# A change to a kernel

A Trainium2 kernel in raw Bass. Each change is traced through the code before it is run; then its result is given, and at the end why.

## The reference

~~~python
import numpy as np
import jax
import jax.numpy as jnp
def _softmax(x, axis=-1):
    return jax.nn.softmax(x, axis=axis)
def _gelu(x):
    return jax.nn.gelu(x, approximate=True)
def _silu(x):
    return jax.nn.silu(x)
def _sigmoid(x):
    return jax.nn.sigmoid(x)
def _layernorm(x, axis=-1, eps=1e-05):
    m = jnp.mean(x, axis=axis, keepdims=True)
    v = jnp.var(x, axis=axis, keepdims=True)
    return (x - m) / jnp.sqrt(v + eps)
def _scatter_add(tgt, idx, src, axis=0):
    return tgt.at[idx].add(src)
def _segment_sum(src, seg, n):
    return jax.ops.segment_sum(src, seg, n)
kernel_name = 'mk_adj_resnorm_d2_adj_r2_c2de1d'
def setup_inputs(seed: int=0):
    np.random.seed(seed)
    _w = jnp.asarray
    def _rec_inputs():
        import jax
        import jax.numpy as jnp
        _gk = jax.random.key(seed)
        x = 7.22e-05 + 1 * jax.random.normal(jax.random.fold_in(_gk, 1), (128, 64, 512), jnp.float32)
        _a = jax.random.bernoulli(jax.random.fold_in(_gk, 2), 0.0625, (64, 64))
        _a = jnp.logical_or(_a, jnp.swapaxes(_a, -1, -2))
        _a = jnp.logical_or(_a, jnp.eye(64, dtype=bool))
        _af = _a.astype(jnp.float32)
        adj = _af
        return (x, adj)
    x, adj = _rec_inputs()
    def _L0_gnn_setup():
        import jax, jax.numpy as jnp
        import numpy as np
        EPS = 1e-08
        def _row_stochastic_causal(A, causal_mask):
            A = A * causal_mask
            deg = jnp.maximum(A.sum(axis=-1, keepdims=True), EPS)
            return A / deg
        key = jax.random.key(seed)
        k = jax.random.split(key, 5)
        B, N, D = (4, 1024, 512)
        s = 1.0 / np.sqrt(D)
        h = jax.random.normal(k[0], (B, N, D), dtype=jnp.float32)
        W_lang = jax.random.normal(k[1], (D, D), dtype=jnp.float32) * s
        W_grav = jax.random.normal(k[2], (D, D), dtype=jnp.float32) * s
        W_V = jax.random.normal(k[3], (D, D), dtype=jnp.float32) * s
        W_O = jax.random.normal(k[4], (D, D), dtype=jnp.float32) * s
        causal_mask = jnp.tril(jnp.ones((N, N), dtype=jnp.float32))
        gate_logit = jnp.zeros((), jnp.float32)
        log_sigma = jnp.zeros((), jnp.float32)
        return {'h': h, 'causal_mask': causal_mask, 'W_lang': W_lang, 'W_grav': W_grav, 'W_V': W_V, 'W_O': W_O, 'gate_logit': gate_logit, 'log_sigma': log_sigma}
    _L0_gnn_all = _L0_gnn_setup()
    _L0_gnn_in = {k: v for k, v in _L0_gnn_all.items() if k in ('W_lang', 'W_grav', 'W_V', 'W_O', 'gate_logit', 'log_sigma')}
    del _L0_gnn_all
    def _L1_gnn_setup():
        import jax, jax.numpy as jnp
        import numpy as np
        DIM = 199
        K_HOP = 3
        def _khop_support(n, k):
            A = np.eye(n, dtype=np.float64)
            idx = np.arange(n)
            A[idx, (idx + 1) % n] = 1.0
            A[(idx + 1) % n, idx] = 1.0
            S = np.linalg.matrix_power(A, k)
            return (S > 0).astype(np.float32)
        key = jax.random.key(seed)
        kx, kk = jax.random.split(key)
        batch, n, f = (128, DIM, 512)
        x = jax.random.normal(kx, (batch, n, f), dtype=jnp.float32)
        support = jnp.asarray(_khop_support(n, K_HOP))
        limit = float(np.sqrt(6.0 / (n + n)))
        kernel = jax.random.uniform(kk, (n, n), minval=-limit, maxval=limit, dtype=jnp.float32)
        bias = jnp.zeros((f,), dtype=jnp.float32)
        return {'x': x, 'support': support, 'kernel': kernel, 'bias': bias}
    _L1_gnn_all = _L1_gnn_setup()
    _L1_gnn_in = {k: v for k, v in _L1_gnn_all.items() if k in ('bias',)}
    del _L1_gnn_all
    return {'x': x, 'adj': adj, 'L0_gnn_W_lang': _L0_gnn_in['W_lang'], 'L0_gnn_W_grav': _L0_gnn_in['W_grav'], 'L0_gnn_W_V': _L0_gnn_in['W_V'], 'L0_gnn_W_O': _L0_gnn_in['W_O'], 'L0_gnn_gate_logit': _L0_gnn_in['gate_logit'], 'L0_gnn_log_sigma': _L0_gnn_in['log_sigma'], 'L1_gnn_bias': _L1_gnn_in['bias']}
def reference(x, adj, L0_gnn_W_lang, L0_gnn_W_grav, L0_gnn_W_V, L0_gnn_W_O, L0_gnn_gate_logit, L0_gnn_log_sigma, L1_gnn_bias):
    import jax
    import jax.numpy as jnp
    def _L0_gnn_ref(h, causal_mask, W_lang, W_grav, W_V, W_O, gate_logit, log_sigma):
        import jax, jax.numpy as jnp
        import numpy as np
        EPS = 1e-08
        def _row_stochastic_causal(A, causal_mask):
            A = A * causal_mask
            deg = jnp.maximum(A.sum(axis=-1, keepdims=True), EPS)
            return A / deg
        z_l = jnp.einsum('bnd,ed->bne', h, W_lang)
        z_g = jnp.einsum('bnd,ed->bne', h, W_grav)
        v = jnp.einsum('bnd,ed->bne', h, W_V)
        N = h.shape[-2]
        not_eye = 1.0 - jnp.eye(N, dtype=h.dtype)
        zn = z_l / jnp.maximum(jnp.linalg.norm(z_l, axis=-1, keepdims=True), EPS)
        A_l = jnp.maximum(jnp.einsum('bnd,bmd->bnm', zn, zn), 0.0) * not_eye
        sq = jnp.sum(z_g * z_g, axis=-1, keepdims=True)
        d2 = jnp.maximum(sq + jnp.swapaxes(sq, -1, -2) - 2.0 * jnp.einsum('bnd,bmd->bnm', z_g, z_g), 0.0)
        sigma = jnp.exp(log_sigma)
        A_g = jnp.exp(-d2 / (2.0 * sigma * sigma)) * not_eye
        K_l = _row_stochastic_causal(A_l, causal_mask)
        K_g = _row_stochastic_causal(A_g, causal_mask)
        w_l = jax.nn.sigmoid(gate_logit)
        K = w_l * K_l + (1.0 - w_l) * K_g
        out = jnp.einsum('bnm,bmd->bnd', K, v)
        return jnp.einsum('bnd,ed->bne', out, W_O)
    def _L1_gnn_ref(x, support, kernel, bias):
        import jax, jax.numpy as jnp
        import numpy as np
        DIM = 199
        K_HOP = 3
        def _khop_support(n, k):
            A = np.eye(n, dtype=np.float64)
            idx = np.arange(n)
            A[idx, (idx + 1) % n] = 1.0
            A[(idx + 1) % n, idx] = 1.0
            S = np.linalg.matrix_power(A, k)
            return (S > 0).astype(np.float32)
        W = support * kernel
        out = jnp.einsum('bnf,nm->bmf', x, W)
        out = out + bias
        return out
    x = _layernorm(x + _L0_gnn_ref(x, adj, L0_gnn_W_lang, L0_gnn_W_grav, L0_gnn_W_V, L0_gnn_W_O, L0_gnn_gate_logit, L0_gnn_log_sigma), axis=-1)
    x = _layernorm(x + _L1_gnn_ref(x, adj, adj, L1_gnn_bias), axis=-1)
    return x
_drawn_inputs = setup_inputs
def setup_inputs(seed=0):
    import zlib
    import numpy as np
    out = dict(_drawn_inputs(seed))
    spreads = {'L1_gnn_bias': (0.0, 0.1)}
    factors = {}
    for name, (base, spread) in spreads.items():
        noise = np.random.default_rng([zlib.crc32(name.encode()), seed]).standard_normal(out[name].shape)
        drawn = base * np.exp(spread * noise) if base else spread * noise
        out[name] = jnp.asarray(drawn.astype(out[name].dtype))
    for name, factor in factors.items():
        out[name] = (out[name] * factor).astype(out[name].dtype)
    return out
~~~

## The kernel

This version passes the check below. Parts that the changes do not touch are left out, as marked.

~~~python
from contextlib import ExitStack
import concourse.bass as bass
from concourse import mybir
GRAPHS, NODES, DIM = 128, 64, 512
PART = 128
TOKENS = GRAPHS * NODES
BLOCK = 512
NB = TOKENS // BLOCK
TPB = BLOCK // PART
DC = DIM // PART
TRI = DC * (DC + 1) // 2
FILLS = 2 * DC + TPB
RING = 4
SQUARE = 32
QUADRANTS = PART // SQUARE
WARM_UP = 8
EPS = 1e-8
LN_EPS = 1e-5
STEPS = ("TURN_A TURN_B SUM_1 SUM_2 SUM_3 SUM_4 SUM_5 SUM_6 SUM_7 SUM DIAG SQ SQ_MAX GRAV_ROWS DIAG_R COS_ROWS "
         "DIAG_LO DIST COS A_LANG A_GRAV DEG DEG_MAX DEG_INV FACTOR SCALED K_SUM K_TURNED").split()
ATTN_STEPS = len(STEPS)
(TURN_B, SUM, DIAG, SQ, SQ_MAX, GRAV_ROWS, DIAG_R, COS_ROWS, DIAG_LO, DIST, COS, A_GRAV, DEG, DEG_MAX,
 DEG_INV, FACTOR, SCALED, K_SUM, K_TURNED) = (STEPS.index(name) + 1 for name in (
     "TURN_B SUM DIAG SQ SQ_MAX GRAV_ROWS DIAG_R COS_ROWS DIAG_LO DIST COS A_GRAV DEG DEG_MAX DEG_INV "
     "FACTOR SCALED K_SUM K_TURNED").split())
def tri(i, j):
    return (i * DC - i * (i - 1) // 2 + (j - i)) * PART
def build(nc, x, xT, adj, w_lang, w_grav, w_v, w_oT, gate, log_sigma, bias, consts, out):
    fp32, fp32r = mybir.dt.float32, mybir.dt.float32r
    ALU, ACT, AX = mybir.AluOpType, mybir.ActivationFunctionType, mybir.AxisListType
    x_blk = x.rearrange("(s t p) d -> s p t d", t=TPB, p=PART)
    out_blk = out.rearrange("(s t p) d -> s p t d", t=TPB, p=PART)
    with ExitStack() as ctx:
        def sb(name, shape, dt=fp32):
            return ctx.enter_context(nc.sbuf_tensor(name, shape, dt))
        def sem(name):
            return ctx.enter_context(nc.semaphore(name))
# ... lines 38 to 49 left out
        turned = sb("turned", [PART, TPB, 2, NODES])
        S = sb("S", [PART, 2, TPB, NODES])
        D = sb("D", [PART, 2, TPB, NODES])
        D_hi = sb("D_hi", [PART, 2, TPB, NODES], fp32r)
        D_lo = sb("D_lo", [PART, 2, TPB, NODES], fp32r)
        same_r = sb("same_r", [PART, PART], fp32r)
        K = sb("K", [PART, TPB, NODES])
        K_turned = sb("K_turned", [PART, TPB, NODES])
        KT = sb("KT", [PART, TPB, PART])
# ... lines 59 to 64 left out
        w_stage = sb("w_stage", [PART, DC, DIM])
        h1_full = w_stage
        o_last = hT
        W1 = sb("W1", [PART, PART])
        W1_hi = sb("W1_hi", [PART, PART], fp32r)
        W1_lo = sb("W1_lo", [PART, PART], fp32r)
        cst = sb("cst", [PART, PART + NODES])
        same = cst[:, 0:PART]
        eye = cst[:, PART:PART + NODES]
        adj2 = sb("adj2", [PART, NODES])
        mask = sb("mask", [PART, NODES])
        bias_b = sb("bias_b", [PART, DIM])
        bias_hi = sb("bias_hi", [1, DIM], fp32r)
        bias_lo = sb("bias_lo", [1, DIM], fp32r)
        ones = sb("ones", [1, PART], fp32r)
        scal = sb("scal", [PART, 2])
        gain = sb("gain", [PART, 2, TPB])
        wtmp = sb("wtmp", [PART, 4])
        neg_c = sb("neg_c", [PART, 1])
        sq = sb("sq", [PART, 2, TPB])
        rq = sb("rq", [PART, TPB])
        rn = sb("rn", [PART, TPB])
        deg = sb("deg", [PART, 2, TPB])
        anchor = sb("anchor", [PART, 1])
        minus_half = sb("minus_half", [PART, TPB])
# ... lines 90 to 97 left out
        ring = [ctx.enter_context(nc.psum_tensor(f"ring{b}", [PART, BLOCK], fp32))
                for b in range(RING)]
        lowp = ctx.enter_context(nc.psum_tensor("lowp", [PART, TPB, 2, PART], fp32))
        highp = ctx.enter_context(nc.psum_tensor("highp", [PART, 2, BLOCK], fp32))
        low2 = lowp[:, :, :, :].rearrange("p (b t) w n -> p b (t w n)", b=2)
        high2 = highp[:, :, :]
        bcast = low2[:, 0, :].rearrange("p (w t n) -> p w t n", w=2, t=TPB)
        mix_bank = [low2[:, 0, :], low2[:, 1, :], high2[:, 0, :], high2[:, 1, :]]
        w_loaded = [sem(f"w_loaded{n}") for n in range(4 * DC)]
        small_loaded = sem("small_loaded")
# ... lines 108 to 114 left out
        dve_setup = sem("dve_setup")
# ... lines 116 to 120 left out
        proj_lo = sem("proj_lo")
        gram_filled = sem("gram_filled")
        attn_step = sem("attn_step")
        diag_hi_ready = sem("diag_hi_ready")
        rnorm_ready = sem("rnorm_ready")
        bcast_filled = sem("bcast_filled")
        exp_ready = sem("exp_ready")
        kt_diag = sem("kt_diag")
        kt_off = sem("kt_off")
# ... lines 130 to 138 left out
        mix_taken = sem("mix_taken")
# ... lines 140 to 143 left out
        SMALL_LOADS = 6
# ... lines 145 to 147 left out
        def ge(eng, semaphore, value):
            if not isinstance(value, int) or value > 0:
                eng.wait_ge(semaphore, value)
        def live(s, back):
            return not isinstance(s, int) or 0 <= s - back < NB
        def pipeline(eng, iteration):
            iteration(0, 0)
            iteration(1, 1)
            with eng.Fori(1, NB // 2 - 1) as i:
                iteration(2 * i, 0)
                iteration(2 * i + 1, 1)
            for s in range(NB - 2, NB + 2):
                iteration(s, s % 2)
# ... lines 161 to 163 left out
        def kt_square(q, m):
            dst = KT[q * SQUARE:(q + 1) * SQUARE, :, m * SQUARE:(m + 1) * SQUARE]
            src = K_turned[m * SQUARE:(m + 1) * SQUARE, :, q % 2 * SQUARE:(q % 2 + 1) * SQUARE]
            return dst, src
        def is_last(k):
            return isinstance(k, int) and k == NB - 1
        HALF = TPB // 2
        LAST_H1 = 2 * TPB * (NB - 1)
        block = ctx.enter_context(nc.Block())
        @block.sync
        def _(sp):
            def load_weight(n, w):
                for c in range(DC):
                    sp.dma_start(w_raw[n][:, c, :], w[c * PART:(c + 1) * PART, :])\
                        .then_inc(w_loaded[n * DC + c], 16)
            load_weight(0, w_lang)
            load_weight(1, w_grav)
            load_weight(2, w_v)
            sp.dma_start(hT[:, :, :], xT[0]).then_inc(hT_loaded, 16)
            load_weight(3, w_oT)
            sp.dma_start(cst[:, :], consts).then_inc(small_loaded, 16)
            for g in range(2):
                sp.dma_start(adj2[g * NODES:(g + 1) * NODES, :], adj).then_inc(small_loaded, 16)
            sp.dma_start(bias_b[:, :], bias.to_broadcast([PART, DIM])).then_inc(small_loaded, 16)
            sp.dma_start(scal[:, 0:1], gate.to_broadcast([PART, 1])).then_inc(small_loaded, 16)
            sp.dma_start(scal[:, 1:2], log_sigma.to_broadcast([PART, 1])).then_inc(small_loaded, 16)
            sp.wait_ge(hT_lo_ready, 1)
            sp.dma_start(hT[:, :, :], xT[1]).then_inc(hT_loaded, 16)
            def iteration(s, p):
                if live(s, 2) and is_last(s - 2):
                    for t in range(TPB):
                        if t < TPB - 1:
                            sp.wait_ge(out_ready, TPB * (s - 2) + t + 1)
                        else:
                            sp.wait_ge(out_ready_dve, 1)
                        sp.dma_start(out_blk[s - 2, :, t, :], o_last[:, t, :]).then_inc(out_stored, 16)
                elif live(s, 2):
                    sp.wait_ge(out_ready, TPB * (s - 1))
                    sp.dma_start(out_blk[s - 2], o[:, :, :]).then_inc(out_stored, 16)
                if live(s, -2):
                    sp.wait_ge(hT_lo_ready, s + 2)
                    sp.dma_start(hT[:, :, :], xT[s + 2]).then_inc(hT_loaded, 16)
                if live(s, 0):
                    if isinstance(s, int) and s == 0:
                        sp.wait_ge(w_lo_ready, 3 * DC)
                    else:
                        sp.wait_ge(ky_taken, TPB * s)
                    sp.dma_start(h[:, :, :], x_blk[s]).then_inc(h_loaded, 16)
            pipeline(sp, iteration)
            sp.wait_ge(out_stored, 16 * (NB - 1 + TPB))
        @block.tensor
        def _(pe):
            def three_pass(dst, terms, done, start=True, stop=True):
                last = None
                for n, (a_hi, a_lo, b_hi, b_lo) in enumerate(terms):
                    pe.matmul(dst, a_hi, b_hi, start=(start and n == 0), stop=False)
                    pe.matmul(dst, a_hi, b_lo, start=False, stop=False)
                    last = pe.matmul(dst, a_lo, b_hi, start=False, stop=(stop and n == len(terms) - 1))
                if done is not None:
                    last.then_inc(done, 1)
# ... lines 224 to 262 left out
            def value_tile(s, p, t):
                if isinstance(s, int) and s == 0 and t == 0:
                    pe.wait_ge(proj_lo, 5 * DC)
                n = 2 * DC + t
                ge(pe, proj_lo, fills_before(s, n) - RING + 1)
                sl = slice(t * PART, (t + 1) * PART)
                three_pass(ring[n % RING][:, :],
                           [(hT_hi[p][:, c, sl], hT_lo[p][:, c, sl], MT_hi[:, c, :], MT_lo[:, c, :])
                            for c in range(DC)], proj_filled)
# ... lines 272 to 289 left out
            def mix_tile(k, t):
                if is_last(k):
                    pe.wait_ge(h1_lo_dve, t + 1)
                else:
                    pe.wait_ge(h1_lo_ready, TPB * k + t + 1)
                three_pass(mix_bank[t],
                           [(W1_hi[:, :], W1_lo[:, :], h1_hi[:, t, :], h1_lo[:, t, :])], mix_filled,
                           start=not is_last(k))
            def broadcast_diagonals(s):
                ge(pe, mix_taken, TPB * (s - 1) + 1)
                pe.wait_ge(attn_step, ATTN_STEPS * s + DIAG_LO)
                pe.matmul(bcast, same_r[:, :], D_hi[:, :, :, :], start=True, stop=False)
                pe.matmul(bcast, same_r[:, :], D_lo[:, :, :, :], start=False, stop=True)\
                    .then_inc(bcast_filled, 1)
            def iteration(s, p):
                cur, prev = live(s, 0), live(s, 1)
                if cur:
                    pe.wait_ge(hT_lo_ready, s + 1)
                    for j in range(DC):
                        project(s, p, 0, j)
                    project(s, p, 1, 0)
                    project(s, p, 1, 1)
                    project(s, p, 1, 2)
                    project(s, p, 1, 3)
                if isinstance(s, int) and s == 0:
                    value_weights()
                    pe.wait_ge(dve_setup, 8)
                if prev:
                    attend_tile(s - 1, 0)
                    attend_tile(s - 1, 1)
                if cur:
                    gram_tile(s, p, 0)
                if prev:
                    attend_tile(s - 1, 2)
                if cur:
                    gram_tile(s, p, 1)
                if prev:
                    attend_tile(s - 1, 3)
                if cur:
                    gram_tile(s, p, 2)
                    gram_tile(s, p, 3)
                if is_last(s):
                    value_tile(s, p, 0)
                    value_tile(s, p, 1)
                    pe.wait_ge(attn_step, ATTN_STEPS * s + SUM)
                    mix_tile(s - 1, 0)
                    mix_tile(s - 1, 1)
                    value_tile(s, p, 2)
                    broadcast_diagonals(s)
                    mix_tile(s - 1, 2)
                    mix_tile(s - 1, 3)
                    value_tile(s, p, 3)
                elif is_last(s - 1):
                    for t in range(TPB):
                        if t >= 2:
                            pe.wait_ge(ky_taken, TPB * (s - 1) + t + 1)
                        pe.matmul(mix_bank[t], ones[:, :], bias_hi[:, :], start=True, stop=False)
                        pe.matmul(mix_bank[t], ones[:, :], bias_lo[:, :], start=False, stop=False)
                    for t in range(TPB):
                        mix_tile(s - 1, t)
                elif cur:
                    value_tile(s, p, 0)
                    value_tile(s, p, 1)
                    if prev:
                        pe.wait_ge(attn_step, ATTN_STEPS * s + SUM)
                        mix_tile(s - 1, 0)
                        mix_tile(s - 1, 1)
                    value_tile(s, p, 2)
                    if prev:
                        mix_tile(s - 1, 2)
                        mix_tile(s - 1, 3)
                    value_tile(s, p, 3)
                    broadcast_diagonals(s)
            pipeline(pe, iteration)
        @block.scalar
        def _(act):
# ... lines 366 to 398 left out
            def iteration(s, p):
                cur, prev, prev2 = live(s, 0), live(s, 1), live(s, 2)
                def h1_hi_tile(t):
                    norm_tile(0, t, h1_hi[:, t, :], r[:, t, :], h1_ready)
                def h1_tile(t):
                    if prev:
                        if t == 0:
                            act.wait_ge(ln_step[0], 4 * s)
                        h1_hi_tile(t)
                        norm_tile(0, t, r[:, t, :], r[:, t, :], h1_ready)
# ... lines 409 to 411 left out
                def take_y(t):
                    if cur:
                        take_hi(s, 2 * DC + t, y_hi[:, t, :])
# ... lines 415 to 447 left out
                if isinstance(s, int) and s == 0:
                    for i in range(DC):
                        act.wait_ge(proj_filled, 4 * DC + i + 1)
                        act.activation(MT_hi[:, i, :], ring[i % RING][:, :], ACT.Copy).then_inc(act_setup, 1)
                def diagonals_hi():
                    act.wait_ge(attn_step, ATTN_STEPS * s + DIAG_R)
                    act.activation(D_hi[:, :, :, :], D[:, :, :, :], ACT.Copy).then_inc(diag_hi_ready, 1)
                def exponentials():
                    act.wait_ge(attn_step, ATTN_STEPS * s + DIST)
                    act.activation(S[:, 1, :, :], S[:, 1, :, :], ACT.Exp, scale=neg_c[:, 0:1])\
                        .then_inc(exp_ready, 1)
                if is_last(s):
                    h1_tile(0)
                    h1_tile(1)
                    h1_tile(2)
                    diagonals_hi()
                    take_y(0)
                    h1_tile(3)
                    take_y(1)
                    take_y(2)
                    exponentials()
                    take_y(3)
                elif is_last(s - 1):
                    for half in range(2):
# ... lines 472 to 476 left out
                elif cur:
# ... lines 478 to 480 left out
                    h1_tile(2)
                    h1_tile(3)
                    take_y(1)
                    diagonals_hi()
                    take_y(2)
                    take_y(3)
                    exponentials()
            act.wait_ge(dve_setup, 9)
            pipeline(act, iteration)
        @block.vector
        def _(dve):
# ... lines 492 to 499 left out
            def small_constants():
                dve.wait_ge(small_loaded, 16 * SMALL_LOADS)
                dve.wait_ge(pool_setup, 3)
                dve.tensor_tensor(mask[:, :], adj2[:, :], eye, ALU.mult).then_inc(dve_setup, 1)
                dve.wait_ge(dve_setup, 1)
                dve.tensor_tensor(mask[:, :], adj2[:, :], mask[:, :], ALU.subtract).then_inc(dve_setup, 1)
                dve.tensor_tensor(adj2[:, :], adj2[:, :], adj2[:, :], ALU.mult).then_inc(dve_setup, 1)
                dve.wait_ge(dve_setup, 3)
                dve.tensor_copy(same_r[:, :], same)
                dve.tensor_scalar(ones[:, :], same[0:1, :], 0.0, 1.0, ALU.mult, ALU.add)
                dve.tensor_copy(bias_hi[:, :], bias_b[0:1, :]).then_inc(dve_setup, 1)
                for g in range(2):
                    rows = slice(g * NODES, (g + 1) * NODES)
                    dve.tensor_tensor(W1[rows, rows], adj2[rows, :], cst[rows, PART:PART + NODES],
                                      ALU.add).then_inc(dve_setup, 1)
                dve.wait_ge(dve_setup, 6)
                dve.tensor_tensor(bias_lo[:, :], bias_b[0:1, :], bias_hi[:, :].bitcast(fp32), ALU.subtract)
                dve.tensor_copy(W1_hi[:, :], W1[:, :]).then_inc(dve_setup, 1)
                dve.wait_ge(dve_setup, 7)
                dve.tensor_tensor(W1_lo[:, :], W1[:, :], W1_hi[:, :].bitcast(fp32), ALU.subtract)\
                    .then_inc(dve_setup, 1)
# ... lines 521 to 547 left out
            setup_taken = taken
            def take_lo(s, n, dst, hi):
                dve.wait_ge(proj_hi, FILLS * s + n + 1)
                dve.tensor_tensor(dst, ring[n % RING][:, :], hi.bitcast(fp32), ALU.subtract)\
                    .then_inc(proj_lo, 1)
            eye_b = eye.unsqueeze(1).to_broadcast([PART, 2 * TPB, NODES])
            eye_t = eye.unsqueeze(1).to_broadcast([PART, TPB, NODES])
            mask_t = mask[:, :].unsqueeze(1).to_broadcast([PART, TPB, NODES])
            def over_cols(v):
                return v.unsqueeze(2).to_broadcast([PART, v.shape[1], NODES])
            S_all = S[:, :, :, :].rearrange("p w t n -> p (w t) n")
            D_all = D[:, :, :, :].rearrange("p w t n -> p (w t) n")
            sq_all = sq[:, :, :].rearrange("p w t -> p (w t)")
            deg_all = deg[:, :, :].rearrange("p w t -> p (w t)")
            gain_all = gain[:, :, :].rearrange("p w t -> p (w t)")
            def iteration(s, p):
                cur, prev, prev2 = live(s, 0), live(s, 1), live(s, 2)
                def attn(k, step):
                    dve.wait_ge(attn_step, ATTN_STEPS * k + step)
                def take_u(n):
                    if cur:
                        take_lo(s, n, UT_lo[:, n % DC, n // DC, :], UT_hi[:, n % DC, n // DC, :])
                def take_y(t):
                    if cur:
                        take_lo(s, 2 * DC + t, y_lo[:, t, :], y_hi[:, t, :])
# ... lines 573 to 588 left out
                def add_bias(t):
                    if prev:
                        if t == 0:
                            ge(dve, out_stored, 16 * (s - 1))
                        dve.wait_ge(mix_filled, TPB * (s - 1) + t + 1)
                        dve.tensor_tensor(o[:, t, :], mix_bank[t], bias_b[:, :], ALU.add)\
                            .then_inc(mix_taken, 1)
                def out_statistics(t):
                    if prev:
                        dve.wait_ge(mix_taken, TPB * (s - 1) + t + 1)
                        statistics(1, t, o[:, t, :])
                def attention_weights(k):
                    attn(k, COS)
                    dve.scalar_tensor_tensor(S[:, 0, :, :], S[:, 0, :, :], 0.0, mask_t, ALU.max, ALU.mult)\
                        .then_inc(attn_step, 1)
                    dve.wait_ge(exp_ready, k + 1)
                    dve.scalar_tensor_tensor(S[:, 1, :, :], S[:, 1, :, :], 1.0, mask_t, ALU.min, ALU.mult)\
                        .then_inc(attn_step, 1)
                    attn(k, A_GRAV)
                    dve.reduce_sum(deg_all, S_all, AX.X).then_inc(attn_step, 1)
                    attn(k, DEG)
                    dve.tensor_scalar(deg_all, deg_all, EPS, None, ALU.max).then_inc(attn_step, 1)
                    attn(k, DEG_MAX)
                    dve.reciprocal(deg_all, deg_all).then_inc(attn_step, 1)
                    attn(k, DEG_INV)
                    dve.tensor_tensor(deg_all, deg_all, gain_all, ALU.mult).then_inc(attn_step, 1)
                    attn(k, FACTOR)
                    dve.tensor_tensor(S_all, S_all, over_cols(deg_all), ALU.mult).then_inc(attn_step, 1)
                def turn_weights(k):
                    attn(k, SCALED)
                    dve.tensor_tensor(K[:, :, :], S[:, 0, :, :], S[:, 1, :, :], ALU.add).then_inc(attn_step, 1)
                    attn(k, K_SUM)
                    dve.transpose(K_turned[:, :, :], K[:, :, :]).then_inc(attn_step, 1)
                    attn(k, K_TURNED)
                    for q in range(QUADRANTS):
                        dst, src = kt_square(q, q ^ 1)
                        dve.tensor_copy(dst, src).then_inc(kt_off, 1)
# ... lines 626 to 702 left out
                def gram():
                    dve.wait_ge(gram_filled, s + 1)
                    for g in range(2):
                        rows = slice(g * NODES, (g + 1) * NODES)
                        dve.transpose(turned[rows, :, :, :], lowp[rows, :, :, rows]).then_inc(attn_step, 1)
                    attn(s, TURN_B)
                    for q in range(QUADRANTS):
                        g, rows = q // 2, slice(q * SQUARE, (q + 1) * SQUARE)
                        for c in range(2):
                            mirror = slice((2 * g + c) * SQUARE, (2 * g + c + 1) * SQUARE)
                            cols, turned_cols = slice(c * SQUARE, (c + 1) * SQUARE), slice(
                                q % 2 * SQUARE, (q % 2 + 1) * SQUARE)
                            dve.tensor_tensor(S[rows, :, :, cols].rearrange("p w t n -> p t w n"),
                                              lowp[rows, :, :, mirror], turned[mirror, :, :, turned_cols],
                                              ALU.add).then_inc(attn_step, 1)
                    attn(s, SUM)
                    dve.tensor_tensor(D_all, S_all, eye_b, ALU.mult).then_inc(attn_step, 1)
                    attn(s, DIAG)
                    dve.reduce_sum(sq_all, D_all, AX.X).then_inc(attn_step, 1)
                    attn(s, SQ)
                    dve.tensor_scalar(rq[:, :], sq[:, 0, :], EPS * EPS, None, ALU.max)\
                        .then_inc(attn_step, 1)
                    dve.scalar_tensor_tensor(S[:, 1, :, :], S[:, 1, :, :], -2.0, over_cols(sq[:, 1, :]),
                                             ALU.mult, ALU.add).then_inc(attn_step, 1)
                def scale_rows():
                    dve.wait_ge(rnorm_ready, s + 1)
                    dve.tensor_tensor(D[:, 0, :, :], eye_t, over_cols(rn[:, :]), ALU.mult)\
                        .then_inc(attn_step, 1)
                    dve.tensor_tensor(S[:, 0, :, :], S[:, 0, :, :], over_cols(rn[:, :]), ALU.mult)\
                        .then_inc(attn_step, 1)
                def diagonals_rest():
                    dve.wait_ge(diag_hi_ready, s + 1)
                    dve.tensor_tensor(D_lo[:, :, :, :], D[:, :, :, :], D_hi[:, :, :, :].bitcast(fp32),
                                      ALU.subtract).then_inc(attn_step, 1)
                def scale_columns():
                    dve.wait_ge(bcast_filled, s + 1)
                    attn(s, COS_ROWS)
                    dve.tensor_tensor(S[:, 1, :, :], bcast[:, 1, :, :], S[:, 1, :, :], ALU.add)\
                        .then_inc(attn_step, 1)
                    dve.tensor_tensor(S[:, 0, :, :], bcast[:, 0, :, :], S[:, 0, :, :], ALU.mult)\
                        .then_inc(attn_step, 1)
                if is_last(s):
                    gram()
                    scale_rows()
                    add_bias(0)
                    diagonals_rest()
                    take_y(0)
                    take_y(1)
                    take_y(2)
                    scale_columns()
                    add_bias(1)
                    add_bias(2)
                    add_bias(3)
                    attention_weights(s)
                    turn_weights(s)
                    take_y(3)
                    out_statistics(0)
                elif is_last(s - 1):
                    def mix_statistics(t):
# ... lines 762 to 764 left out
                elif cur:
                    gram()
                    take_y(0)
                    scale_rows()
                    take_y(1)
                    add_bias(0)
                    add_bias(1)
                    diagonals_rest()
                    take_y(2)
                    add_bias(2)
                    add_bias(3)
                    out_statistics(0)
                    scale_columns()
                    take_y(3)
                    attention_weights(s)
            pipeline(dve, iteration)
        @block.gpsimd
        def _(pool):
            pool.memset(W1[:, :], 0.0).then_inc(pool_setup, 1)
            pool.memset(KT[:, :, :], 0.0).then_inc(pool_setup, 1)
            pool.memset(minus_half[:, :], -0.5).then_inc(pool_setup, 1)
            pool.memset(minus_one[:, :], -1.0).then_inc(pool_setup, 1)
            pool.memset(ln_eps[:, :], LN_EPS).then_inc(pool_setup, 1)
            pool.wait_ge(pool_setup, 5)
            def split_hT(k, p):
                pool.wait_ge(hT_hi_ready, k + 1)
                pool.tensor_tensor(hT_lo[p][:, :, :], hT[:, :, :], hT_hi[p][:, :, :].bitcast(fp32),
                                   ALU.subtract).then_inc(hT_lo_ready, 1)
            def norm_factors(n, k, tiles=range(TPB), part=0):
                sl = slice(tiles[0], tiles[-1] + 1)
                step = 4 * k + 4 * part
                pool.wait_ge(stat[n], 2 * TPB * k + 2 * len(tiles) * (part + 1))
                pool.tensor_tensor(var_e[n][:, sl], mv[n][:, sl, 1], ln_eps[:, sl], ALU.add)\
                    .then_inc(ln_step[n], 1)
                pool.tensor_tensor(neg_m[n][:, sl], mv[n][:, sl, 0], minus_one[:, sl], ALU.mult)\
                    .then_inc(ln_step[n], 1)
                pool.wait_ge(ln_step[n], step + 2)
                pool.tensor_tensor(rstd[n][:, sl], var_e[n][:, sl], minus_half[:, sl], ALU.pow)\
                    .then_inc(ln_step[n], 1)
                pool.wait_ge(ln_step[n], step + 3)
                pool.tensor_tensor(shift[n][:, sl], neg_m[n][:, sl], rstd[n][:, sl], ALU.mult)\
                    .then_inc(ln_step[n], 1)
            def norm_halves(n, k):
                for half in range(2):
                    norm_factors(n, k, range(half * HALF, (half + 1) * HALF), half)
            def iteration(s, p):
                cur, prev, prev2 = live(s, 0), live(s, 1), live(s, 2)
                def h1_rest(t):
                    if prev and not is_last(s - 1):
                        pool.wait_ge(h1_ready, 2 * (TPB * (s - 1) + t + 1))
                        pool.tensor_tensor(h1_lo[:, t, :], r[:, t, :], h1_hi[:, t, :].bitcast(fp32),
                                           ALU.subtract).then_inc(h1_lo_ready, 1)
                if prev2 and is_last(s - 2):
                    norm_halves(1, s - 2)
                elif prev2:
                    norm_factors(1, s - 2)
                if live(s, -1):
                    split_hT(s + 1, 1 - p)
                if prev and is_last(s - 1):
                    norm_halves(0, s - 1)
                elif prev:
                    norm_factors(0, s - 1)
                def inverse_norms():
                    pool.wait_ge(attn_step, ATTN_STEPS * s + SQ_MAX)
                    pool.tensor_tensor(rn[:, :], rq[:, :], minus_half[:, :], ALU.pow)\
                        .then_inc(rnorm_ready, 1)
                h1_rest(0)
                h1_rest(1)
                if cur:
                    inverse_norms()
                h1_rest(2)
                h1_rest(3)
            split_hT(0, 0)
            pipeline(pool, iteration)
def kernel(x, adj, L0_gnn_W_lang, L0_gnn_W_grav, L0_gnn_W_V, L0_gnn_W_O, L0_gnn_gate_logit,
           L0_gnn_log_sigma, L1_gnn_bias):
    import numpy as np
    import concourse.bacc as bacc
    from concourse.bass_utils import run_bass_kernel_spmd
    x = np.ascontiguousarray(x).reshape(TOKENS, DIM)
    same = np.zeros((PART, PART), np.float32)
    for g in range(PART // NODES):
        same[g * NODES:(g + 1) * NODES, g * NODES:(g + 1) * NODES] = 1.0
    arrays = {
        "x": x,
        "xT": np.ascontiguousarray(x.reshape(NB, BLOCK, DC, PART).transpose(0, 3, 2, 1)),
# ... lines 851 to 855 left out
        "gate": np.asarray(L0_gnn_gate_logit).reshape(1, 1),
        "log_sigma": np.asarray(L0_gnn_log_sigma).reshape(1, 1),
        "bias": np.ascontiguousarray(L1_gnn_bias).reshape(1, DIM),
        "consts": np.concatenate(
            [same,
             np.concatenate([np.eye(NODES, dtype=np.float32)] * (PART // NODES))], axis=1),
    }
    nc = bacc.Bacc("TRN2", target_bir_lowering=False, num_devices=1)
    aps = {n: nc.dram_tensor(n, a.shape, mybir.dt.from_np(a.dtype), kind="ExternalInput").ap()
           for n, a in arrays.items()}
    aps["out"] = nc.dram_tensor("out", (TOKENS, DIM), mybir.dt.float32, kind="ExternalOutput").ap()
# ... lines 867 to 870 left out
~~~

## The check

Each version is built for the chip and then run in the instruction-level simulator with its race detector on. The run must end, and the outputs must be finite and agree with the reference within bounds. A version can fail by a data race, a semaphore race, a deadlock, NaN or inf, wrong values, a read of memory that it has not written, or a refusal by the build. The simulator fills memory that was never written with NaN and refuses most reads of bytes that still belong to an earlier tile. The race detector takes semaphore waits and drains, with what follows from them, as order. Queue order serves between TensorE's matmuls and transposes, except in the row-tile case below; on another engine it does not order a compute instruction's write after an earlier compute instruction's read, whatever the distance. It also counts as data races, when nothing orders them, two engines on one PSUM bank and 32-partition quadrant, reads included; two matmuls from different row tiles of one tiling mode into one bank and quadrant; and two Pool instructions in which different Q7 cores both read or both write the same 16 partitions, the cores being counted from each operand's start partition. A wait on an engine's compute instruction covers its earlier compute instructions. Most reads of SBUF or PSUM bytes last written under another tensor's name are refused, padding included.

## Change 1, to the kernel above

~~~diff
--- before.py
+++ after.py
@@ -16,16 +16,16 @@
 WARM_UP = 8
 EPS = 1e-8
 LN_EPS = 1e-5
-STEPS = ("TURN_A TURN_B SUM_1 SUM_2 SUM_3 SUM_4 SUM_5 SUM_6 SUM_7 SUM DIAG SQ SQ_MAX GRAV_ROWS DIAG_R COS_ROWS "
-         "DIAG_LO DIST COS A_LANG A_GRAV DEG DEG_MAX DEG_INV FACTOR SCALED K_SUM K_TURNED").split()
+STEPS = ("TURN_A TURN_B SUM_1 SUM_2 SUM_3 SUM_4 SUM_5 SUM_6 SUM_7 SUM DIAG SQ SQ_MAX GRAV_ROWS SCALE_SPREAD "
+         "SCALE_TURNED COS_ROWS DIST COS A_LANG A_GRAV DEG DEG_MAX DEG_INV FACTOR SCALED K_SUM K_TURNED").split()
 ATTN_STEPS = len(STEPS)
-(TURN_B, SUM, DIAG, SQ, SQ_MAX, GRAV_ROWS, DIAG_R, COS_ROWS, DIAG_LO, DIST, COS, A_GRAV, DEG, DEG_MAX,
+(TURN_B, SUM, DIAG, SQ, SQ_MAX, GRAV_ROWS, SCALE_SPREAD, SCALE_TURNED, COS_ROWS, DIST, COS, A_GRAV, DEG, DEG_MAX,
  DEG_INV, FACTOR, SCALED, K_SUM, K_TURNED) = (STEPS.index(name) + 1 for name in (
-     "TURN_B SUM DIAG SQ SQ_MAX GRAV_ROWS DIAG_R COS_ROWS DIAG_LO DIST COS A_GRAV DEG DEG_MAX DEG_INV "
+     "TURN_B SUM DIAG SQ SQ_MAX GRAV_ROWS SCALE_SPREAD SCALE_TURNED COS_ROWS DIST COS A_GRAV DEG DEG_MAX DEG_INV "
      "FACTOR SCALED K_SUM K_TURNED").split())
 def tri(i, j):
     return (i * DC - i * (i - 1) // 2 + (j - i)) * PART
-def build(nc, x, xT, adj, w_lang, w_grav, w_v, w_oT, gate, log_sigma, bias, consts, out):
+def build(nc, x, xT, adj, w_lang, w_grav, w_v, w_oT, gate, log_sigma, bias, eyes, out):
     fp32, fp32r = mybir.dt.float32, mybir.dt.float32r
     ALU, ACT, AX = mybir.AluOpType, mybir.ActivationFunctionType, mybir.AxisListType
     x_blk = x.rearrange("(s t p) d -> s p t d", t=TPB, p=PART)
@@ -50,9 +50,9 @@
         turned = sb("turned", [PART, TPB, 2, NODES])
         S = sb("S", [PART, 2, TPB, NODES])
         D = sb("D", [PART, 2, TPB, NODES])
-        D_hi = sb("D_hi", [PART, 2, TPB, NODES], fp32r)
-        D_lo = sb("D_lo", [PART, 2, TPB, NODES], fp32r)
-        same_r = sb("same_r", [PART, PART], fp32r)
+        scale_spread = sb("scale_spread", [PART, 2 * TPB, SQUARE])
+        scale_turned = sb("scale_turned", [PART, 2, TPB, SQUARE])
+        scale_cols = sb("scale_cols", [PART, 2, TPB, NODES])
         K = sb("K", [PART, TPB, NODES])
         K_turned = sb("K_turned", [PART, TPB, NODES])
         KT = sb("KT", [PART, TPB, PART])
@@ -68,9 +68,7 @@
         W1 = sb("W1", [PART, PART])
         W1_hi = sb("W1_hi", [PART, PART], fp32r)
         W1_lo = sb("W1_lo", [PART, PART], fp32r)
-        cst = sb("cst", [PART, PART + NODES])
-        same = cst[:, 0:PART]
-        eye = cst[:, PART:PART + NODES]
+        eye = sb("eye", [PART, NODES])
         adj2 = sb("adj2", [PART, NODES])
         mask = sb("mask", [PART, NODES])
         bias_b = sb("bias_b", [PART, DIM])
@@ -81,9 +79,8 @@
         gain = sb("gain", [PART, 2, TPB])
         wtmp = sb("wtmp", [PART, 4])
         neg_c = sb("neg_c", [PART, 1])
-        sq = sb("sq", [PART, 2, TPB])
-        rq = sb("rq", [PART, TPB])
-        rn = sb("rn", [PART, TPB])
+        scale = sb("scale", [PART, 2, TPB])
+        sq_max = sb("sq_max", [PART, TPB])
         deg = sb("deg", [PART, 2, TPB])
         anchor = sb("anchor", [PART, 1])
         minus_half = sb("minus_half", [PART, TPB])
@@ -101,7 +98,6 @@
         highp = ctx.enter_context(nc.psum_tensor("highp", [PART, 2, BLOCK], fp32))
         low2 = lowp[:, :, :, :].rearrange("p (b t) w n -> p b (t w n)", b=2)
         high2 = highp[:, :, :]
-        bcast = low2[:, 0, :].rearrange("p (w t n) -> p w t n", w=2, t=TPB)
         mix_bank = [low2[:, 0, :], low2[:, 1, :], high2[:, 0, :], high2[:, 1, :]]
         w_loaded = [sem(f"w_loaded{n}") for n in range(4 * DC)]
         small_loaded = sem("small_loaded")
@@ -121,9 +117,9 @@
         proj_lo = sem("proj_lo")
         gram_filled = sem("gram_filled")
         attn_step = sem("attn_step")
-        diag_hi_ready = sem("diag_hi_ready")
+        scale_own = sem("scale_own")
+        scale_off = sem("scale_off")
         rnorm_ready = sem("rnorm_ready")
-        bcast_filled = sem("bcast_filled")
         exp_ready = sem("exp_ready")
         kt_diag = sem("kt_diag")
         kt_off = sem("kt_off")
@@ -165,6 +161,9 @@
             dst = KT[q * SQUARE:(q + 1) * SQUARE, :, m * SQUARE:(m + 1) * SQUARE]
             src = K_turned[m * SQUARE:(m + 1) * SQUARE, :, q % 2 * SQUARE:(q % 2 + 1) * SQUARE]
             return dst, src
+        def scale_square(q, m):
+            dst = scale_cols[q * SQUARE:(q + 1) * SQUARE, :, :, m % 2 * SQUARE:(m % 2 + 1) * SQUARE]
+            return dst, scale_turned[m * SQUARE:(m + 1) * SQUARE, :, :, :]
         def is_last(k):
             return isinstance(k, int) and k == NB - 1
         HALF = TPB // 2
@@ -181,7 +180,7 @@
             load_weight(2, w_v)
             sp.dma_start(hT[:, :, :], xT[0]).then_inc(hT_loaded, 16)
             load_weight(3, w_oT)
-            sp.dma_start(cst[:, :], consts).then_inc(small_loaded, 16)
+            sp.dma_start(eye[:, :], eyes).then_inc(small_loaded, 16)
             for g in range(2):
                 sp.dma_start(adj2[g * NODES:(g + 1) * NODES, :], adj).then_inc(small_loaded, 16)
             sp.dma_start(bias_b[:, :], bias.to_broadcast([PART, DIM])).then_inc(small_loaded, 16)
@@ -295,12 +294,6 @@
                 three_pass(mix_bank[t],
                            [(W1_hi[:, :], W1_lo[:, :], h1_hi[:, t, :], h1_lo[:, t, :])], mix_filled,
                            start=not is_last(k))
-            def broadcast_diagonals(s):
-                ge(pe, mix_taken, TPB * (s - 1) + 1)
-                pe.wait_ge(attn_step, ATTN_STEPS * s + DIAG_LO)
-                pe.matmul(bcast, same_r[:, :], D_hi[:, :, :, :], start=True, stop=False)
-                pe.matmul(bcast, same_r[:, :], D_lo[:, :, :, :], start=False, stop=True)\
-                    .then_inc(bcast_filled, 1)
             def iteration(s, p):
                 cur, prev = live(s, 0), live(s, 1)
                 if cur:
@@ -335,7 +328,6 @@
                     mix_tile(s - 1, 0)
                     mix_tile(s - 1, 1)
                     value_tile(s, p, 2)
-                    broadcast_diagonals(s)
                     mix_tile(s - 1, 2)
                     mix_tile(s - 1, 3)
                     value_tile(s, p, 3)
@@ -359,7 +351,6 @@
                         mix_tile(s - 1, 2)
                         mix_tile(s - 1, 3)
                     value_tile(s, p, 3)
-                    broadcast_diagonals(s)
             pipeline(pe, iteration)
         @block.scalar
         def _(act):
@@ -449,9 +440,11 @@
                     for i in range(DC):
                         act.wait_ge(proj_filled, 4 * DC + i + 1)
                         act.activation(MT_hi[:, i, :], ring[i % RING][:, :], ACT.Copy).then_inc(act_setup, 1)
-                def diagonals_hi():
-                    act.wait_ge(attn_step, ATTN_STEPS * s + DIAG_R)
-                    act.activation(D_hi[:, :, :, :], D[:, :, :, :], ACT.Copy).then_inc(diag_hi_ready, 1)
+                def scale_squares():
+                    act.wait_ge(attn_step, ATTN_STEPS * s + SCALE_TURNED)
+                    for q in range(QUADRANTS):
+                        dst, src = scale_square(q, q)
+                        act.activation(dst, src, ACT.Copy).then_inc(scale_own, 1)
                 def exponentials():
                     act.wait_ge(attn_step, ATTN_STEPS * s + DIST)
                     act.activation(S[:, 1, :, :], S[:, 1, :, :], ACT.Exp, scale=neg_c[:, 0:1])\
@@ -460,12 +453,12 @@
                     h1_tile(0)
                     h1_tile(1)
                     h1_tile(2)
-                    diagonals_hi()
                     take_y(0)
+                    scale_squares()
+                    exponentials()
                     h1_tile(3)
                     take_y(1)
                     take_y(2)
-                    exponentials()
                     take_y(3)
                 elif is_last(s - 1):
                     for half in range(2):
@@ -481,10 +474,10 @@
                     h1_tile(2)
                     h1_tile(3)
                     take_y(1)
-                    diagonals_hi()
+                    scale_squares()
+                    exponentials()
                     take_y(2)
                     take_y(3)
-                    exponentials()
             act.wait_ge(dve_setup, 9)
             pipeline(act, iteration)
         @block.vector
@@ -500,17 +493,16 @@
             def small_constants():
                 dve.wait_ge(small_loaded, 16 * SMALL_LOADS)
                 dve.wait_ge(pool_setup, 3)
-                dve.tensor_tensor(mask[:, :], adj2[:, :], eye, ALU.mult).then_inc(dve_setup, 1)
+                dve.tensor_tensor(mask[:, :], adj2[:, :], eye[:, :], ALU.mult).then_inc(dve_setup, 1)
                 dve.wait_ge(dve_setup, 1)
                 dve.tensor_tensor(mask[:, :], adj2[:, :], mask[:, :], ALU.subtract).then_inc(dve_setup, 1)
                 dve.tensor_tensor(adj2[:, :], adj2[:, :], adj2[:, :], ALU.mult).then_inc(dve_setup, 1)
                 dve.wait_ge(dve_setup, 3)
-                dve.tensor_copy(same_r[:, :], same)
-                dve.tensor_scalar(ones[:, :], same[0:1, :], 0.0, 1.0, ALU.mult, ALU.add)
+                dve.tensor_scalar(ones[:, :], w_stage[0:1, 0, 0:PART], 0.0, 1.0, ALU.mult, ALU.add)
                 dve.tensor_copy(bias_hi[:, :], bias_b[0:1, :]).then_inc(dve_setup, 1)
                 for g in range(2):
                     rows = slice(g * NODES, (g + 1) * NODES)
-                    dve.tensor_tensor(W1[rows, rows], adj2[rows, :], cst[rows, PART:PART + NODES],
+                    dve.tensor_tensor(W1[rows, rows], adj2[rows, :], eye[rows, :],
                                       ALU.add).then_inc(dve_setup, 1)
                 dve.wait_ge(dve_setup, 6)
                 dve.tensor_tensor(bias_lo[:, :], bias_b[0:1, :], bias_hi[:, :].bitcast(fp32), ALU.subtract)
@@ -550,14 +542,13 @@
                 dve.wait_ge(proj_hi, FILLS * s + n + 1)
                 dve.tensor_tensor(dst, ring[n % RING][:, :], hi.bitcast(fp32), ALU.subtract)\
                     .then_inc(proj_lo, 1)
-            eye_b = eye.unsqueeze(1).to_broadcast([PART, 2 * TPB, NODES])
-            eye_t = eye.unsqueeze(1).to_broadcast([PART, TPB, NODES])
+            eye_b = eye[:, :].unsqueeze(1).to_broadcast([PART, 2 * TPB, NODES])
             mask_t = mask[:, :].unsqueeze(1).to_broadcast([PART, TPB, NODES])
             def over_cols(v):
                 return v.unsqueeze(2).to_broadcast([PART, v.shape[1], NODES])
             S_all = S[:, :, :, :].rearrange("p w t n -> p (w t) n")
             D_all = D[:, :, :, :].rearrange("p w t n -> p (w t) n")
-            sq_all = sq[:, :, :].rearrange("p w t -> p (w t)")
+            scale_all = scale[:, :, :].rearrange("p w t -> p (w t)")
             deg_all = deg[:, :, :].rearrange("p w t -> p (w t)")
             gain_all = gain[:, :, :].rearrange("p w t -> p (w t)")
             def iteration(s, p):
@@ -718,43 +709,45 @@
                     attn(s, SUM)
                     dve.tensor_tensor(D_all, S_all, eye_b, ALU.mult).then_inc(attn_step, 1)
                     attn(s, DIAG)
-                    dve.reduce_sum(sq_all, D_all, AX.X).then_inc(attn_step, 1)
+                    dve.reduce_sum(scale_all, D_all, AX.X).then_inc(attn_step, 1)
                     attn(s, SQ)
-                    dve.tensor_scalar(rq[:, :], sq[:, 0, :], EPS * EPS, None, ALU.max)\
+                    dve.tensor_scalar(sq_max[:, :], scale[:, 0, :], EPS * EPS, None, ALU.max)\
                         .then_inc(attn_step, 1)
-                    dve.scalar_tensor_tensor(S[:, 1, :, :], S[:, 1, :, :], -2.0, over_cols(sq[:, 1, :]),
+                    dve.scalar_tensor_tensor(S[:, 1, :, :], S[:, 1, :, :], -2.0, over_cols(scale[:, 1, :]),
                                              ALU.mult, ALU.add).then_inc(attn_step, 1)
                 def scale_rows():
                     dve.wait_ge(rnorm_ready, s + 1)
-                    dve.tensor_tensor(D[:, 0, :, :], eye_t, over_cols(rn[:, :]), ALU.mult)\
+                    dve.tensor_copy(scale_spread[:, :, :], scale_all.unsqueeze(2).to_broadcast(
+                        [PART, 2 * TPB, SQUARE])).then_inc(attn_step, 1)
+                    attn(s, SCALE_SPREAD)
+                    dve.transpose(scale_turned[:, :, :, :].rearrange("p w t n -> p (w t) n"),
+                                  scale_spread[:, :, :]).then_inc(attn_step, 1)
+                    dve.tensor_tensor(S[:, 0, :, :], S[:, 0, :, :], over_cols(scale[:, 0, :]), ALU.mult)\
                         .then_inc(attn_step, 1)
-                    dve.tensor_tensor(S[:, 0, :, :], S[:, 0, :, :], over_cols(rn[:, :]), ALU.mult)\
+                def scale_columns():
+                    attn(s, SCALE_TURNED)
+                    for q in range(QUADRANTS):
+                        dst, src = scale_square(q, q ^ 1)
+                        dve.tensor_copy(dst, src).then_inc(scale_off, 1)
+                    dve.wait_ge(scale_off, QUADRANTS * (s + 1))
+                    dve.wait_ge(scale_own, QUADRANTS * (s + 1))
+                    attn(s, COS_ROWS)
+                    dve.tensor_tensor(S[:, 1, :, :], scale_cols[:, 1, :, :], S[:, 1, :, :], ALU.add)\
                         .then_inc(attn_step, 1)
-                def diagonals_rest():
-                    dve.wait_ge(diag_hi_ready, s + 1)
-                    dve.tensor_tensor(D_lo[:, :, :, :], D[:, :, :, :], D_hi[:, :, :, :].bitcast(fp32),
-                                      ALU.subtract).then_inc(attn_step, 1)
-                def scale_columns():
-                    dve.wait_ge(bcast_filled, s + 1)
-                    attn(s, COS_ROWS)
-                    dve.tensor_tensor(S[:, 1, :, :], bcast[:, 1, :, :], S[:, 1, :, :], ALU.add)\
-                        .then_inc(attn_step, 1)
-                    dve.tensor_tensor(S[:, 0, :, :], bcast[:, 0, :, :], S[:, 0, :, :], ALU.mult)\
+                    dve.tensor_tensor(S[:, 0, :, :], scale_cols[:, 0, :, :], S[:, 0, :, :], ALU.mult)\
                         .then_inc(attn_step, 1)
                 if is_last(s):
                     gram()
                     scale_rows()
+                    take_y(0)
+                    scale_columns()
                     add_bias(0)
-                    diagonals_rest()
-                    take_y(0)
                     take_y(1)
-                    take_y(2)
-                    scale_columns()
-                    add_bias(1)
-                    add_bias(2)
-                    add_bias(3)
                     attention_weights(s)
                     turn_weights(s)
+                    for t in range(1, TPB):
+                        add_bias(t)
+                    take_y(2)
                     take_y(3)
                     out_statistics(0)
                 elif is_last(s - 1):
@@ -766,17 +759,19 @@
                     gram()
                     take_y(0)
                     scale_rows()
+                    gram()
+                    take_y(0)
+                    scale_rows()
+                    scale_columns()
                     take_y(1)
                     add_bias(0)
                     add_bias(1)
-                    diagonals_rest()
                     take_y(2)
+                    attention_weights(s)
                     add_bias(2)
                     add_bias(3)
                     out_statistics(0)
-                    scale_columns()
                     take_y(3)
-                    attention_weights(s)
             pipeline(dve, iteration)
         @block.gpsimd
         def _(pool):
@@ -826,7 +821,7 @@
                     norm_factors(0, s - 1)
                 def inverse_norms():
                     pool.wait_ge(attn_step, ATTN_STEPS * s + SQ_MAX)
-                    pool.tensor_tensor(rn[:, :], rq[:, :], minus_half[:, :], ALU.pow)\
+                    pool.tensor_tensor(scale[:, 0, :], sq_max[:, :], minus_half[:, :], ALU.pow)\
                         .then_inc(rnorm_ready, 1)
                 h1_rest(0)
                 h1_rest(1)
@@ -842,9 +837,6 @@
     import concourse.bacc as bacc
     from concourse.bass_utils import run_bass_kernel_spmd
     x = np.ascontiguousarray(x).reshape(TOKENS, DIM)
-    same = np.zeros((PART, PART), np.float32)
-    for g in range(PART // NODES):
-        same[g * NODES:(g + 1) * NODES, g * NODES:(g + 1) * NODES] = 1.0
     arrays = {
         "x": x,
         "xT": np.ascontiguousarray(x.reshape(NB, BLOCK, DC, PART).transpose(0, 3, 2, 1)),
@@ -856,9 +848,7 @@
         "gate": np.asarray(L0_gnn_gate_logit).reshape(1, 1),
         "log_sigma": np.asarray(L0_gnn_log_sigma).reshape(1, 1),
         "bias": np.ascontiguousarray(L1_gnn_bias).reshape(1, DIM),
-        "consts": np.concatenate(
-            [same,
-             np.concatenate([np.eye(NODES, dtype=np.float32)] * (PART // NODES))], axis=1),
+        "eyes": np.concatenate([np.eye(NODES, dtype=np.float32)] * (PART // NODES)),
     }
     nc = bacc.Bacc("TRN2", target_bir_lowering=False, num_devices=1)
     aps = {n: nc.dram_tensor(n, a.shape, mybir.dt.from_np(a.dtype), kind="ExternalInput").ap()
~~~

### Trace

1. Hunks in order.
 - STEPS: DIAG_R and DIAG_LO go, SCALE_SPREAD and SCALE_TURNED come; still 28 names.
 - Buffers: D_hi, D_lo, same_r, cst, sq, rq, rn go; scale_spread, scale_turned, scale_cols, eye, scale, sq_max come.
 - `bcast`, a view of one lowp bank, goes. Semaphores diag_hi_ready and bcast_filled go; scale_own and scale_off come.
 - `scale_square` is added; the load into cst becomes one into eye.
 - TensorE: `broadcast_diagonals` and both calls go.
 - ScalarE: `scale_squares` replaces `diagonals_hi`; exponentials move earlier.
 - VectorE set-up: `ones` now comes from w_stage; eye is used directly.
 - VectorE loop: gram names, `scale_rows`, `scale_columns`, the order in the last block, and the order in the `cur` block.
 - Pool: inverse norms write scale[:, 0]. Host: consts becomes eyes.

2. Step numbering. TURN_A 1, TURN_B 2, SUM 10, DIAG 11, SQ 12, SQ_MAX 13, GRAV_ROWS 14, SCALE_SPREAD 15, SCALE_TURNED 16, COS_ROWS 17, DIST 18, COS 19, A_LANG 20, A_GRAV 21, through SCALED 26, K_SUM 27, K_TURNED 28. Each block must therefore add exactly 28 to attn_step. One gram gives 2 + 8 + 1 + 1 + 1 + 1 = 14; scale_rows gives 3, to 17; scale_columns gives 2, to 19. With one call of each the numbers agree.

3. Scale path data. `scale_spread` repeats each of 8 values 32 times, so the shape is [128, 8, 32]. The 32x32 transposes put, within a quadrant, the partition's values along the columns. `scale_square(q, q)` writes the quadrant's own half of scale_cols on ScalarE, and `(q, q ^ 1)` the other half on VectorE. For q = 2, m = 3 the columns are 32:64 of graph 1, which is right. Each copy has one input, so the two-input quadrant hazard that the Trainium skill describes on its VectorE page does not arise. Halves are disjoint, and both semaphores are awaited at 4(s+1) before scale_cols is read. That part holds.

4. Removed waits. bcast_filled and diag_hi_ready lose both their increments and their waits, so nothing hangs on them. The `mix_taken` wait inside broadcast_diagonals protected that bank for the broadcast; gram_tile's own waits are left out and are not judged.

5. `ones` from w_stage. `dve.tensor_scalar(ones[:, :], w_stage[0:1, 0, 0:PART], 0.0, 1.0, ...)` needs finite, written bytes. Who writes w_stage before this point? `w_raw` is in lines left out, as is the code ahead of small_constants. It stays open and carries no verdict.

6. Last block. VectorE: gram, scale_rows, take_y(0), scale_columns, add_bias(0), take_y(1), attention_weights. ScalarE: take_y(0), scale_squares, exponentials, h1_tile(3), take_y(1). scale_columns needs scale_own, which needs SCALE_TURNED, already issued. Exponentials need DIST from scale_columns. take_y(1) on VectorE needs the ScalarE take_y(1), which follows exponentials. No cycle in the printed lines.

7. The `cur` block. Its new text reads, in order:
 `gram()`, `take_y(0)`, `scale_rows()`, `gram()`, `take_y(0)`, `scale_rows()`, `scale_columns()`, `take_y(1)`.
 The first three are unchanged context lines, and the added lines repeat them. Is the repetition really executed? The hunk header gives 17 old and 19 new lines; three removed and five added lines give exactly that, so both copies are present. Every s from 0 to 14 runs gram and scale_rows twice.

8. Run s = 0 by hand. First gram takes attn_step to 14, first scale_rows to 17. The second gram begins: `dve.wait_ge(gram_filled, s + 1)` asks for 1, already met. Two transposes write `turned` on rows 0:64 and 64:128 and will bring attn_step to 18 and 19. Then `attn(s, TURN_B)` waits for attn_step >= 2, met long before. The next eight instructions read `turned[mirror, :, :, turned_cols]`. Does anything order those reads after the new transposes? The only wait between is for 2, which does not cover them. The Trainium skill's VectorE page states that the drain does not make a same-engine read-after-write safe without a semaphore. So this is an unordered write and read of turned.

9. Same loop, other engines. ScalarE in `scale_squares` waits for 16, met by the first scale_rows, and reads scale_turned. The second scale_rows transposes into scale_turned again, and no VectorE wait on scale_own stands before it; that wait comes only in scale_columns. ScalarE's read and VectorE's write are thus unordered.
 Further, `exponentials` waits for DIST = 18. The count reaches 18 at the first transpose of the second gram, before the second gram has rewritten S[:, 1]. ScalarE then reads and writes S[:, 1, :, :] in place while VectorE's SUM instructions write the same S. That is another unordered pair across engines.

10. Does the surplus block instead of race? All waits are wait_ge and the surplus only raises counts: attn_step by 17 a block and proj_lo by 1. Waits are met early, never starved, in the printed code. With s = 0 ending at 17 + 26 = 43 before K is turned, TensorE's `ATTN_STEPS * s + SUM` = 38 at s = 1 is already met when gram(1) starts, so mix_tile(0, 0) may write a lowp bank while VectorE still reads it. The extra proj_lo likewise lets a ring bank be refilled early.

11. Semaphore race instead? attn_step is incremented only by VectorE in printed lines, in queue order; the waits are met by earlier increments rather than by rival engines. The fault is missing data order, so the data race describes it better.

12. Pool check. `scale[:, 0, :]` is written once per s after SQ_MAX, and the first scale_rows waits on rnorm_ready. The second reduce_sum then replaces those inverse norms with raw sums, and Pool does not run again for that s. The second scale_rows would multiply by squared norms: wrong values as well, behind the races.

13. Weighing. Certain on every schedule from s = 0: turned is read after an uncovered write, and scale_turned and S are shared with ScalarE without order. The wrong scale values would show only in the output comparison. NaN is possible but later. Forecast: the race detector stops it at the second gram of the first block.

Verdict before the run: it fails with a data race (chance of passing: 2 in 100).

### Result

The version produced NaN or inf.

~~~text
NonfiniteError: dt.float32@S_set+256:[[512, 128], [1, 256]]_acted has 512 nonfinite elements, 1.5625%
~~~

## Trying a fix

Steps 7 and 9 found it: `exponentials` ran on unfinished distances. `S_set+256` with `[[512, 128], [1, 256]]` is `S[:, 1]`; its 512 nonfinite elements, 1.5625%, match 128 rows times `TPB` 4, one diagonal each, still negative there. The repair must leave one call of each.

~~~diff
--- before.py
+++ after.py
@@ -760,7 +760,4 @@
                     take_y(0)
                     scale_rows()
-                    gram()
-                    take_y(0)
-                    scale_rows()
                     scale_columns()
                     take_y(1)
~~~

One gram, scale_rows and scale_columns add 14, 3 and 2, so attn_step reaches DIST only when the column norms are added, and each block ends at 28 steps. proj_lo again rises once per tile. The remaining risk is in left-out lines: gram_tile's waits must cover add_bias(0) and add_bias(1), which now follow COS, and w_stage must be written before `ones` reads it. No cycle shows in the printed waits, so a pass is likely. Chance of passing: 88 in 100.

The patched version passed the check.

The pass confirms that the fault sat in the repeated calls, and that neither the waits of `gram_tile` nor the read of `w_stage`, both resting on left-out lines, is refused by the check. The patched version was not run on a chip. The patch cures the fault and gives up no part of the change and no overlap that it meant to add. The last block already calls each helper once, so nothing else needs mending there.

## Why change 1 failed

The deciding rule comes from the code: a `wait_ge` on a running count with fixed step numbers needs exactly 28 increments a block, each at its own step. Before the change, one `gram()` a block kept DIST, then also 18, as the count of the add that finishes `S[:, 1]`.

What `S[:, 1]` holds early is the result of GRAV_ROWS, -2·G_ij + sq_i, which on the diagonal is -sq_i, about -512 for these inputs. The scale `neg_c` is negative (its set-up is left out; likely -1/2 with log_sigma 0), so the Exp there is about exp(256), infinite in fp32. It was the first copy's GRAV_ROWS that was read: the second copy's comes behind the unordered reads of `turned` from step 8, and no race was reported.

A chip would be harmed (not run). `ALU.min` with 1.0 and the zero diagonal of `mask` would hide these infinities, but the second `reduce_sum` replaces the inverse norms with raw sums, and later waits pass early.

The trace in hindsight. Step 13 went wrong: "NaN is possible but later". Step 9 had already found that "The count reaches 18 at the first transpose of the second gram", yet the trace never put a number into the Exp. It assumed that the race detector would speak first. The printed `-2.0, over_cols(scale[:, 1, :])`, 512 features of unit size and the reference's `jnp.exp(-d2 / (2.0 * sigma * sigma))` with log_sigma 0 were enough to expect the overflow before the run, though the line that sets `neg_c` is left out.

The counts in steps 2, 7, 8 and 10 hold. The races of steps 8 and 9 follow from the code, but no message names them; likely the nonfinite check stopped the run before any was reported. Step 12's wrong values follow from the code as well. All of these need the second copies, which the patched version lacks. The read of w_stage left open in step 5 stands in the patched version, and the check accepts it.

To carry over. When an edit repeats or adds increments on a semaphore whose waits are fixed step numbers, recount the block, find which wait is met early, and evaluate what the early reader computes, above all an exponential of a half-finished sum.
